# A change to a kernel

A Trainium2 kernel in raw Bass. Each change is traced through the code before it is run; then its result is given, and at the end why.

## The inputs

From the reference program:

~~~python
kernel_name = 'mk_seq_postln_d1_jaxref_r8_1ee1c7'
~~~

The reference program's inputs, by name, type and shape:

~~~text
L0_attn_x: float32 [16, 256, 128]
L0_attn_Wq: float32 [128, 128]
L0_attn_Wk: float32 [128, 128]
L0_attn_Wv: float32 [128, 128]
L0_attn_Wo: float32 [128, 128]
L0_attn_bo: float32 [128]
L0_ffn_ln1_g: float32 [128]
L0_ffn_ln1_b: float32 [128]
L0_ffn_ln2_g: float32 [128]
L0_ffn_ln2_b: float32 [128]
L0_ffn_wq: float32 [128, 128]
L0_ffn_bq: float32 [128]
L0_ffn_wk: float32 [128, 128]
L0_ffn_bk: float32 [128]
L0_ffn_wv: float32 [128, 128]
L0_ffn_bv: float32 [128]
L0_ffn_wo: float32 [128, 128]
L0_ffn_bo: float32 [128]
L0_ffn_gate_w: float32 [128, 8]
L0_ffn_gate_b: float32 [8]
L0_ffn_w1: float32 [8, 128, 512]
L0_ffn_b1: float32 [8, 512]
L0_ffn_w2: float32 [8, 512, 128]
L0_ffn_b2: float32 [8, 128]
~~~

## The kernel

This version passes the check below. Parts that the changes do not touch are left out, as marked.

~~~python
from contextlib import ExitStack
import concourse.bass as bass
from concourse import mybir
F32 = mybir.dt.float32
BF16 = mybir.dt.bfloat16
U32 = mybir.dt.uint32
I32 = mybir.dt.int32
ALU = mybir.AluOpType
ACT = mybir.ActivationFunctionType
AX = mybir.AxisListType
P = 128
B, S, D = 16, 256, 128
H, HD = 16, 8
HH = H // 2
BLK = S // P
JOBS = 2 * B
E, F = 8, 512
FC = F // P
TOK = B * S
TERMS = 3
PAIR_ROWS = 6 * HD
M_ROWS = PAIR_ROWS + TERMS
LOAD_DMAS = 4
UNITS = (6, 8)
LATE_O = (5, 4)
EPS = 1e-5
SCALE = HD ** -0.5
MASKED = -3.0e38
ROW = 2 * D + 4
TOKEN_AT = 2 * D
REGION = TOK + P
W_COLS = F + FC + D
TILES = TOK // P + E - 1
ONE_ONE = 0x3F803F80
NOWHERE = 1 << 20
def layer_of(job):
    return 0 if job < B else 1
def unit_base(job, layer):
    return job * (2 * UNITS[0]) if layer == 0 else job * (2 * UNITS[1]) - B * 2 * (UNITS[1] - UNITS[0])
def run_slots(eng, slot):
    for n in range(-3, 4):
        slot(n // 2, n % 2, n)
    with eng.Fori(2, 6) as i:
        for par in range(2):
            slot(i, par, 4 + par)
    for n in range(12, 20):
        slot(n // 2, n % 2, n)
    with eng.Fori(10, 14) as i:
        for par in range(2):
            slot(i, par, 20 + par)
    for n in range(28, 34):
        slot(n // 2, n % 2, n)
def run_tiles(eng, first, end, step):
    for t in range(first, 6):
        step(0, t)
    with eng.Fori(0, 5) as i:
        for t in range(6, 12):
            step(i, t)
    for t in range(36, end):
        step(0, t)
HOLDS = {}
def hold(eng, sem, value):
    eng.wait_ge(sem, value)
    if not isinstance(value, int):
        eng.sem_inc(HOLDS[eng.engine], 1)
def is_job(k):
    return 0 <= k < JOBS
def seq_postln_kernel(nc, x, Wq, Wk, Wv, Wo, bo, ln1_g, ln1_b, ln2_g, ln2_b, wq, bq, wk, bk, wv, bv,
                      wo, bo1, gate_w, gate_b, w1, b1, w2, b2, out):
    with ExitStack() as ctx:
        def sb(name, shape, dt=F32):
            return ctx.enter_context(nc.sbuf_tensor(name, shape, dt))
        def psum(name, shape):
            return ctx.enter_context(nc.psum_tensor(name, shape, F32))
        def sem(name):
            return ctx.enter_context(nc.semaphore(name))
        parts_dram = nc.dram_tensor("parts_dram", [2, 2 * TERMS, HD, H, S], BF16).ap()
        x1_dram = nc.dram_tensor("x1_dram", [B, S, D], F32).ap()
        rows_dram = nc.dram_tensor("rows_dram", [E * REGION + P, ROW], F32).ap()
# ... lines 80 to 142 left out
        base = sb("base", [P, E])
        at = sb("at", [P, BLK, E])
        slot_u = sb("slot_u", [P, 2, BLK], U32)
        pad_rows = sb("pad_rows", [P, ROW])
# ... lines 147 to 154 left out
        row_terms = sb("row_terms", [P, TILES, E])
        tile_e_i = sb("tile_e_i", [P, TILES], I32)
        tile_row_i = sb("tile_row_i", [P, TILES], I32)
        trow = sb("trow", [P, 6, ROW])
        tT = sb("tT", [P, 3, D])
# ... lines 160 to 183 left out
        x1_out = [sem(f"x1_out{p}") for p in range(2)]
        rows_out = [sem(f"rows_out{p}") for p in range(2)]
        pads_out = sem("pads_out")
        trow_in = [sem(f"trow_in{p}") for p in range(6)]
# ... lines 188 to 192 left out
        max_scored = sem("max_scored")
        max_reduced = sem("max_reduced")
        exp_scored = sem("exp_scored")
        exp_done = sem("exp_done")
        masked = sem("masked")
        pv_done = sem("pv_done")
        m_turned = sem("m_turned")
        m_step = sem("m_step")
        m_split = sem("m_split")
        m_rows_ready = sem("m_rows_ready")
        x_turned = sem("x_turned")
        xT_ready = sem("xT_ready")
        qk_scored = sem("qk_scored")
        qk_first = sem("qk_first")
        qk_rested = sem("qk_rested")
        qk_second = sem("qk_second")
        qk_split = sem("qk_split")
        v_scored = sem("v_scored")
        v_ready = sem("v_ready")
        acc_copied = sem("acc_copied")
        o_turned = sem("o_turned")
        den_inverted = sem("den_inverted")
        o_ready = sem("o_ready")
        oo_turned = sem("oo_turned")
        ooT_ready = sem("ooT_ready")
        projected = sem("projected")
        xb_ready = sem("xb_ready")
        y_ready = sem("y_ready")
        y_stats = sem("y_stats")
        y_moments = sem("y_moments")
        y_var = sem("y_var")
        y_rstd = sem("y_rstd")
        y_normed = sem("y_normed")
        in_stats = sem("in_stats")
        in_moments = sem("in_moments")
        in_var = sem("in_var")
        in_rstd = sem("in_rstd")
        xhat_ready = sem("xhat_ready")
        y_scaled = sem("y_scaled")
        y_gained = sem("y_gained")
        rows_ready = sem("rows_ready")
        hn_turned = sem("hn_turned")
        hnT_ready = sem("hnT_ready")
        gated = sem("gated")
        logits_read = sem("logits_read")
        route_step = sem("route_step")
        onehot_ready = sem("onehot_ready")
        ranked = sem("ranked")
        rank_step = sem("rank_step")
        base_moved = sem("base_moved")
        slots_ready = sem("slots_ready")
        plan_step = sem("plan_step")
        base_ready = sem("base_ready")
        plan_ready = sem("plan_ready")
        t_turned = sem("t_turned")
        tT_ready = sem("tT_ready")
        wt_ready = sem("wt_ready")
        resid_ready = sem("resid_ready")
        mid_scored = sem("mid_scored")
        midT_ready = sem("midT_ready")
        y_scored = sem("y_scored")
        z_ready = sem("z_ready")
        z_stats = sem("z_stats")
        z_moments = sem("z_moments")
        z_sd = sem("z_sd")
        z_rstd = sem("z_rstd")
        z_out = sem("z_out")
        for e in (nc.vector, nc.gpsimd, nc.sync):
            HOLDS[e.engine] = sem(f"holds{len(HOLDS) % 3}")
        ROUTE_STEPS = 3
        RANK_STEPS = 2
        N_CONSTS = 6 + 2 + 2 + 3 + 2 + 2
        CONST_STEPS = 19
        IDENT_STEPS = 3
        block = ctx.enter_context(nc.Block())
        def pad_regions(eng, experts):
            eng.wait_ge(base_ready, 1)
            for e in experts:
                at_row = eng.value_load(base_i[0:1, e:e + 1], min_val=0, max_val=E * REGION)
                eng.dma_start(rows_dram[bass.ds(at_row, P)], pad_rows[:]).then_inc(pads_out, 16)
        @block.sync
        def _(sp):
            def load_input(i, par, n, d):
                k, g, p = n + d, i + (par + d) // 2, (par + d) % 2
                if k >= 2:
                    hold(sp, x_turned, 2 * i + par + d - 1)
                if layer_of(k) == 0:
                    src = x[2 * g + p]
                else:
                    hold(sp, x1_out[p], 16 * (g - B // 2 + 1))
                    src = x1_dram[2 * g + p - B]
                sp.dma_start(xin[:, p], src.rearrange("(b p) f -> p b f", p=P)).then_inc(xin_in[p], 16)
            def load_residual(i, par, n):
                if n >= 2:
                    hold(sp, y_ready, 2 * i + par - 1)
                    if layer_of(n - 2) == 1:
                        hold(sp, rows_ready, 2 * i + par - 1 - B)
                if layer_of(n) == 0:
                    src = x[2 * i + par]
                else:
                    src = x1_dram[2 * i + par - B]
                sp.dma_start(xres[:, par], src.rearrange("(b p) f -> p b f", p=P)).then_inc(xres_in[par], 16)
            def store_parts(i, par, n, d):
                k, g, p = n + d, i + (par + d) // 2, (par + d) % 2
                hold(sp, qk_split, 2 * i + par + d + 1)
                if k >= 2:
                    for hf in range(2):
                        hold(sp, ops_in[2 * p + hf], 16 * LOAD_DMAS * g)
                sp.dma_start(parts_dram[p].rearrange("s d h t -> (d h) s t"), parts[:, p]).then_inc(parts_out[p], 16)
            def load_ops(i, par, n, d, hf):
                k, g, p = n + d, i + (par + d) // 2, (par + d) % 2
                r = 2 * p + hf
                hold(sp, parts_out[p], 16 * (g + 1))
                if k >= 2:
                    hold(sp, exp_scored, unit_base(2 * i + par + d - 2, layer_of(k - 2)) + (hf + 1) * UNITS[layer_of(k - 2)])
                else:
                    hold(sp, zeros_ready, 1)
                    hold(sp, consts_ready, CONST_STEPS)
                heads = slice(hf * HH, (hf + 1) * HH)
                to = 0
                for n_parts in (3, 2, 1):
                    src = parts_dram[p].rearrange("s d h t -> (s d) h t")
                    n_rows, apart = n_parts * HD, (2 * TERMS - n_parts) * HD
                    pair = bass.AP(src.tensor, src[0:1, heads].offset, [[H * S, n_rows], [apart * H * S, 2], [1, HH * S]])
                    sp.dma_start(qk_ops[to:to + n_rows, r].rearrange("p t h s -> p t (h s)"), pair).then_inc(ops_in[r], 16)
                    to += n_rows
                sp.dma_start(qk_ops[PAIR_ROWS:M_ROWS, r, 0].rearrange("s h t -> s (h t)"), zero_rows[:]).then_inc(ops_in[r], 16)
            def load_max(i, par, n, d, hf):
                g, p = i + (par + d) // 2, (par + d) % 2
                r = 2 * p + hf
                hold(sp, m_rows_ready, 2 * (2 * i + par + d) + hf + 1)
                sp.dma_start(qk_ops[PAIR_ROWS:M_ROWS, r, 0].rearrange("s h t -> s (h t)"), m_rows[:, hf]).then_inc(m_in[r], 16)
            def store_x1(i, par, n):
                g, p = i + (par - 1) // 2, (par - 1) % 2
                hold(sp, y_normed, 2 * i + par)
                sp.dma_start(x1_dram[2 * g + p].rearrange("(b p) f -> p b f", p=P), yn[:, p]).then_inc(x1_out[p], 16)
            load_input(-2, 1, -3, 3)
            for t, w in enumerate((Wq, Wk)):
                sp.dma_start(w_in[:, 0, t], w).then_inc(first_in, 16)
            load_input(-2, 1, -3, 4)
            sp.dma_start(w_in[:, 0, 2], Wv).then_inc(consts_in, 16)
            for t, w in enumerate((wq, wk, wv)):
                sp.dma_start(w_in[:, 1, t], w).then_inc(consts_in, 16)
            for l, w in enumerate((Wo, wo)):
                sp.dma_start(w_out[:, l], w).then_inc(consts_in, 16)
            sp.dma_start(bo_all[:, 0], bo.partition_broadcast(P)).then_inc(consts_in, 16)
            sp.dma_start(bo_all[:, 1], bo1.partition_broadcast(P)).then_inc(consts_in, 16)
            for t, v in enumerate((bq, bk)):
                sp.dma_start(bqk[:, t:t + 1], v.unsqueeze(1)).then_inc(consts_in, 16)
            for t, v in enumerate((ln1_g, ln1_b)):
                sp.dma_start(ln1[:, t:t + 1], v.unsqueeze(1)).then_inc(consts_in, 16)
# ... lines 344 to 367 left out
        def _(pe):
# ... lines 369 to 448 left out
            def turn_max(i, par, n, d, hf):
                job = 2 * i + par + d
                pe.wait_ge(m_split, 2 * job + hf + 1)
                if hf == 1:
                    pe.wait_ge(m_rows_ready, 2 * job + 1)
                else:
                    pe.wait_ge(v_ready, job + 1)
                nc.tensor.matmul(ps_mv[0:TERMS * HH * BLK, 0:P], m_parts[:].rearrange("p t h -> p (t h)"), ident_b[:],
                                 start=True, stop=True, skip_group_check=True).then_inc(m_turned, 1)
            def score_v(i, par, n):
                k, p = n + 1, (par + 1) % 2
                if k == 0:
                    pe.wait_ge(xT_ready, 1)
                else:
                    pe.wait_ge(m_rows_ready, 2 * (2 * i + par + 1))
                for blk in range(BLK):
                    last = nc.tensor.matmul(ps_mv[:, blk * P:(blk + 1) * P], xT[:, p, blk * P:(blk + 1) * P],
                                            w_in[:, layer_of(k), 2], start=True, stop=True, skip_group_check=True)
                last.then_inc(v_scored, 1)
# ... lines 468 to 483 left out
            def score_qk(i, par, n, t):
                k, p = n + 3, (par + 3) % 2
                if t == 0:
                    pe.wait_ge(xT_ready, 2 * i + par + 4)
                last = nc.tensor.matmul(ps_x[:, t * S:(t + 1) * S], w_in[:, layer_of(k), t], xT[:, p],
                                        start=True, stop=True, skip_group_check=True)
                if t == 1:
                    last.then_inc(qk_scored, 1)
            def turn_o(i, par, n, d, hf):
                job = 2 * i + par + d
                pe.wait_ge(acc_copied, 2 * job + hf + 1)
                for blk in range(BLK):
                    last = nc.tensor.transpose(ps_acc[hf][:, blk * P:(blk + 1) * P], oT[:, hf, blk * P:(blk + 1) * P], ident[:])
                last.then_inc(o_turned, 1)
            def turn_oo(i, par, n):
                pe.wait_ge(o_ready, 2 * (2 * i + par))
                for blk in range(BLK):
                    last = nc.tensor.transpose(ps_acc[1][:, blk * P:(blk + 1) * P], o[:, blk, :], ident[:])
                last.then_inc(oo_turned, 1)
            def project(i, par, n):
                pe.wait_ge(ooT_ready, 2 * i + par)
                for blk in range(BLK):
                    last = nc.tensor.matmul(ps_acc[1][:, blk * P:(blk + 1) * P], ooT[:, blk * P:(blk + 1) * P],
                                            w_out[:, layer_of(n - 1)], start=True, stop=True, skip_group_check=True)
                last.then_inc(projected, 1)
            def turn_hn(i, par, n):
                pe.wait_ge(rows_ready, 2 * i + par - 1 - B)
                if is_job(n + 2):
                    pe.wait_ge(qk_rested, 2 * i + par + 3)
                if n - 3 >= B:
                    pe.wait_ge(base_moved, 2 * i + par - 2 - B)
                for blk in range(BLK):
                    last = nc.tensor.transpose(ps_x[:, blk * P:(blk + 1) * P], rows[:, par, blk, 0:D], ident[:])
                last.then_inc(hn_turned, 1)
            def gate(i, par, n):
                pe.wait_ge(hnT_ready, 2 * i + par - 1 - B)
                for blk in range(BLK):
                    last = nc.tensor.matmul(ps_x[:, blk * E:(blk + 1) * E], hnT[:, blk * P:(blk + 1) * P], gate_w_sb[:],
                                            start=True, stop=True, skip_group_check=True)
                last.then_inc(gated, 1)
            def rank(i, par, n):
                pe.wait_ge(onehot_ready, 2 * i + par - 1 - B)
                if is_job(n + 3):
                    pe.wait_ge(qk_rested, 2 * i + par + 4)
                nc.tensor.matmul(ps_x[:, 0:BLK * E], below_b[:], onehot_b[:].rearrange("p b e -> p (b e)"),
                                 start=True, stop=False, skip_group_check=True)
                nc.tensor.matmul(ps_x[:, E:BLK * E], ones_b[:], onehot_b[:, 0], start=False, stop=True, skip_group_check=True)
                for blk in range(BLK):
                    last = nc.tensor.matmul(ps_x[:, BLK * E:(BLK + 1) * E], ones_b[:], onehot_b[:, blk],
                                            start=(blk == 0), stop=(blk == BLK - 1), skip_group_check=True)
                last.then_inc(ranked, 1)
            pe.wait_ge(consts_ready, IDENT_STEPS)
            pe.wait_ge(first_in, 32)
            def step(i, par, n, hf):
                units = max(UNITS[layer_of(k)] for k in (n, n + 1) if is_job(k)) if is_job(n) or is_job(n + 1) else 8
                for u in range(units):
                    if is_job(n + 1) and u < UNITS[layer_of(n + 1)]:
                        max_unit(i, par, n, hf, u)
                    late = (n, 0) if hf == 1 else (n - 1, 1)
                    if is_job(late[0]) and u in (0, 1):
                        d = late[0] - n
                        if u == 1:
                            probs_v(i, par, n, d, late[1], 3)
                        elif layer_of(late[0]) == 0:
                            probs_v(i, par, n, d, late[1], 2)
                    if is_job(n) and u < UNITS[layer_of(n)]:
                        exp_unit(i, par, n, hf, u)
                        early = {3: 0, 5: 1} if layer_of(n) == 0 else {3: 0, 5: 1, 7: 2}
                        if u in early:
                            probs_v(i, par, n, 0, hf, early[u])
                    if u == 2:
                        if hf == 0 and is_job(n):
                            turn_max(i, par, n, 0, 1)
                        if hf == 1 and is_job(n + 1):
                            turn_max(i, par, n, 1, 0)
                        if hf == 1 and is_job(n + 3):
                            turn_x(i, par, n)
                    if u == 2 and hf == 0 and is_job(n - 1):
                        turn_o(i, par, n, -1, 1)
                    if u == 3:
                        if hf == 0 and is_job(n + 1):
                            score_v(i, par, n)
                        if hf == 1 and is_job(n):
                            turn_o(i, par, n, 0, 0)
                    if u == 4 and hf == 0 and is_job(n - 2) and layer_of(n - 2) == 1:
                        turn_hn(i, par, n)
                    if u == LATE_O[n <= B] and hf == 0 and is_job(n - 1):
                        turn_oo(i, par, n)
                    if u == LATE_O[n <= B] + 1 and hf == 0 and is_job(n - 1):
                        project(i, par, n)
                    if u in (4, 5) and hf == 1 and is_job(n + 3):
                        score_qk(i, par, n, u - 4)
                    if u == 6 and hf == 0 and is_job(n - 2) and layer_of(n - 2) == 1:
                        gate(i, par, n)
                    if u == 7 and hf == 1 and is_job(n - 2) and layer_of(n - 2) == 1:
                        rank(i, par, n)
            def slot(i, par, n):
                if n == -1:
                    pe.wait_ge(consts_in, 16 * N_CONSTS)
                    pe.wait_ge(consts_ready, CONST_STEPS)
                step(i, par, n, 0)
                step(i, par, n, 1)
            run_slots(pe, slot)
            pe.wait_ge(biases_in, 16 * 2)
            pe.wait_ge(slots_ready, B)
            nc.tensor.transpose(ps_x[:, 0:E * FC], b1_in[:], ident[0:E * FC, 0:E * FC]).then_inc(b1_turned, 1)
            pe.wait_ge(biases_ready, 1)
            pe.wait_ge(plan_ready, 1)
            pe.wait_ge(experts_in, 16 * 2 * E)
            def turn_t(i, t):
                pe.wait_ge(trow_in[t % 6], 16 * (i + t // 6 + 1))
                if t >= 2:
                    pe.wait_ge(tT_ready, 6 * i + t - 1)
                nc.tensor.transpose((ps_x, ps_exp[1])[t % 2][:, 0:P], trow[:, t % 6, 0:D], ident[:]).then_inc(t_turned, 1)
            def mid_t(i, t):
                bank = (ps_max[0], ps_max[1], ps_exp[0])[t % 3]
                pe.wait_ge(tT_ready, 6 * i + t + 1)
                pe.wait_ge(wt_ready, 6 * i + t + 1)
                if t >= 3:
                    pe.wait_ge(midT_ready, 6 * i + t - 2)
                for c in range(FC):
                    last = nc.tensor.matmul(bank[:, c * P:(c + 1) * P], wt[:, t % 3, c * P:(c + 1) * P], tT[:, t % 3],
                                            start=True, stop=True, skip_group_check=True)
                last.then_inc(mid_scored, 1)
            def y_t(i, t, number):
                bank = (ps_mv, ps_acc[0], ps_acc[1])[t % 3]
                e = pe.value_load(tile_e_i[0:1, bass.ds(number, 1)], min_val=0, max_val=E - 1)
                pe.wait_ge(midT_ready, 6 * i + t + 1)
                if t >= 3:
                    pe.wait_ge(z_ready, 6 * i + t - 2)
                for c in range(FC):
                    last = nc.tensor.matmul(bank[:, 0:D], midT[:, t % 3, c * P:(c + 1) * P],
                                            w2_sb[:, bass.ds(e * F + c * D, D)], start=(c == 0), stop=(c == FC - 1),
                                            skip_group_check=True)
                last.then_inc(y_scored, 1)
            def expert_step(i, t):
                if t + 2 < TILES:
                    turn_t(i, t + 2)
                if 0 <= t + 1 < TILES:
                    mid_t(i, t + 1)
                if 0 <= t:
                    y_t(i, t, 6 * i + t)
            run_tiles(pe, -2, TILES, expert_step)
        @block.scalar
        def _(act):
            def exp_unit(i, par, n, hf, u):
                l = layer_of(n)
                job = 2 * i + par
                done = unit_base(job, l) + hf * UNITS[l] + u
                act.wait_ge(exp_scored, done + 1)
                if u == 0 and n >= 1:
                    act.wait_ge(pv_done, 2 * job - 2 + hf + 1)
                nc.scalar.activation(probs[:, hf, u], ps_exp[u % 2][:], ACT.Exp, scale=SCALE).then_inc(exp_done, 1)
            def load_expert(e):
                act.dma_start(w1_all[:, e * W_COLS:e * W_COLS + F], w1[e]).then_inc(experts_in, 16)
                act.dma_start(w2_sb[:, e * F:(e + 1) * F].rearrange("p (c h) -> p c h", c=FC),
                              w2[e].rearrange("(c p) h -> p c h", p=P)).then_inc(experts_in, 16)
            def copy_max(i, par, n, d, hf):
                k, g, p = n + d, i + (par + d) // 2, (par + d) % 2
                act.wait_ge(m_turned, 2 * (2 * i + par + d) + hf + 1)
                if k >= 1:
                    act.wait_ge(m_in[2 * ((p + 1) % 2) + hf], 16 * (g + p))
                nc.scalar.activation(m_rows[:, hf], ps_mv[0:TERMS * HH * BLK, 0:P],
                                     ACT.Copy).then_inc(m_rows_ready, 1)
            def copy_xT(i, par, n):
                k, p = n + 3, (par + 3) % 2
                job = 2 * i + par + 3
                act.wait_ge(x_turned, job + 1)
                if k >= 2:
                    act.wait_ge(v_scored, job - 1)
                if layer_of(k) == 0:
                    ins = nc.scalar.activation(xT[:, p], ps_x[:, 0:S], ACT.Copy)
                else:
                    ins = nc.scalar.activation(xT[:, p], ps_x[:, 0:S], ACT.Identity, bias=ln1[:, 1:2], scale=ln1[:, 0:1])
                ins.then_inc(xT_ready, 1)
            def first_qk(i, par, n):
                k, g, p = n + 3, i + (par + 3) // 2, (par + 3) % 2
                act.wait_ge(qk_scored, 2 * i + par + 4)
                if k >= 2:
                    act.wait_ge(parts_out[p], 16 * g)
                if layer_of(k) == 0:
                    ins = nc.scalar.activation(parts[:, p, 0:6:5], ps_x[:].rearrange("p (t s) -> p t s", t=2), ACT.Copy)
                else:
                    for t in range(2):
                        ins = nc.scalar.activation(parts[:, p, 5 * t], ps_x[:, t * S:(t + 1) * S], ACT.Identity,
                                                   bias=bqk[:, t:t + 1])
                ins.then_inc(qk_first, 1)
            def second_qk(i, par, n):
                p = (par + 3) % 2
                act.wait_ge(qk_rested, 2 * i + par + 4)
                nc.scalar.activation(parts[:, p, 1:5:3], rest[:], ACT.Copy).then_inc(qk_second, 1)
            def copy_acc(i, par, n, d, hf):
                k = n + d
                job = 2 * i + par + d
                act.wait_ge(pv_done, 2 * job + hf + 1)
                if k >= 1:
                    act.wait_ge(o_turned, 2 * job - 2 + hf + 1)
                nc.scalar.activation(oT[:, hf], ps_acc[hf][:, 0:S], ACT.Copy).then_inc(acc_copied, 1)
            def copy_ooT(i, par, n):
                act.wait_ge(oo_turned, 2 * i + par)
                if n >= 2:
                    act.wait_ge(projected, 2 * i + par - 1)
                nc.scalar.activation(ooT[:], ps_acc[1][:, 0:S], ACT.Copy).then_inc(ooT_ready, 1)
            def copy_hnT(i, par, n):
                act.wait_ge(hn_turned, 2 * i + par - 1 - B)
                if n - 3 >= B:
                    act.wait_ge(gated, 2 * i + par - 2 - B)
                nc.scalar.activation(hnT[:], ps_x[:, 0:S], ACT.Copy).then_inc(hnT_ready, 1)
# ... lines 692 to 717 left out
            def slot(i, par, n):
                if n == 0:
                    act.wait_ge(consts_in, 16 * N_CONSTS)
                step(i, par, n, 0)
                step(i, par, n, 1)
# ... lines 723 to 728 left out
            def relu_mid(i, t):
                bank = (ps_max[0], ps_max[1], ps_exp[0])[t % 3]
                act.wait_ge(mid_scored, 6 * i + t + 1)
                if t >= 3:
                    act.wait_ge(y_scored, 6 * i + t - 2)
                for c in range(FC):
                    ins = nc.scalar.activation(midT[:, t % 3, c * P:(c + 1) * P], bank[:, c * P:(c + 1) * P], ACT.Relu,
                                               bias=wt[:, t % 3, F + c:F + c + 1])
                ins.then_inc(midT_ready, 1)
            def copy_tT(i, t):
                act.wait_ge(t_turned, 6 * i + t + 1)
                if t >= 3:
                    act.wait_ge(mid_scored, 6 * i + t - 2)
                nc.scalar.activation(tT[:, t % 3], (ps_x, ps_exp[1])[t % 2][:, 0:P], ACT.Copy).then_inc(tT_ready, 1)
            def deviation_t(i, t):
                r = t % 3
                act.wait_ge(z_moments, 6 * i + t + 1)
                if t >= 3:
                    act.wait_ge(z_rstd, 6 * i + t - 2)
                nc.scalar.activation(zsd[:, r:r + 1], zmv[:, r, 1:2], ACT.Sqrt, bias=eps[:]).then_inc(z_sd, 1)
            def expert_step(i, t):
                if 0 <= t < TILES:
                    relu_mid(i, t)
                if t + 2 < TILES:
                    copy_tT(i, t + 2)
                if 0 <= t - 1:
                    deviation_t(i, t - 1)
            run_tiles(act, -2, TILES + 1, expert_step)
        @block.vector
        def _(dve):
# ... lines 759 to 806 left out
            def invert_denominators(i, par, n, d, hf):
                job = 2 * i + par + d
                dve.wait_ge(o_turned, 2 * job + hf + 1)
                heads = ps_acc[hf][:, 0:S].rearrange("p (b h c) -> p b h c", b=BLK, h=HH)
                nc.vector.reciprocal(rden[:, hf], heads[:, :, :, HD]).then_inc(den_inverted, 1)
            def scale_o(i, par, n, d, hf):
                k = n + d
                job = 2 * i + par + d
                heads = ps_acc[hf][:, 0:S].rearrange("p (b h c) -> p b h c", b=BLK, h=HH)
                dve.wait_ge(den_inverted, 2 * job + hf + 1)
                if hf == 0 and k >= 1:
                    dve.wait_ge(oo_turned, job)
                nc.vector.tensor_tensor(o[:, :, hf * HH * HD:(hf + 1) * HH * HD].rearrange("p b (h c) -> p b h c", h=HH),
                                        heads[:, :, :, 0:HD],
                                        rden[:, hf].unsqueeze(3).to_broadcast([P, BLK, HH, HD]),
                                        ALU.mult).then_inc(o_ready, 1)
            def add_residual(i, par, n):
                job = 2 * i + par - 1
                dve.wait_ge(projected, job + 1)
                dve.wait_ge(xb_ready, job + 1)
                if n >= 2:
                    if layer_of(n - 2) == 0:
                        dve.wait_ge(y_normed, job)
                    else:
                        dve.wait_ge(y_gained, job - B)
                nc.vector.tensor_tensor(y[:], ps_acc[1][:, 0:S].rearrange("p (b f) -> p b f", b=BLK), xb[:],
                                        ALU.add).then_inc(y_ready, 1)
            def y_statistics(i, par, n):
                job = 2 * i + par - 1
                dve.wait_ge(y_ready, job + 1)
                if n >= 2:
                    dve.wait_ge(y_moments, job)
                for blk in range(BLK):
                    ins = nc.vector.bn_stats(st_y[:, blk], y[:, blk])
                ins.then_inc(y_stats, 1)
            def y_mean_var(i, par, n):
                job = 2 * i + par - 1
                hold(dve, y_stats, job + 1)
                for blk in range(BLK):
                    ins = nc.vector.bn_aggr(mv_y[:, blk], st_y[:, blk])
                ins.then_inc(y_moments, 1)
            def normalise_y(i, par, n):
                g, p = i + (par - 1) // 2, (par - 1) % 2
                dve.wait_ge(y_rstd, 2 * i + par)
                if n >= 3:
                    dve.wait_ge(x1_out[p], 16 * g)
                for blk in range(BLK):
                    ins = nc.vector.tensor_scalar(yn[:, p, blk], y[:, blk], mv_y[:, blk, 0:1], rstd_y[:, blk:blk + 1],
                                                  ALU.subtract, ALU.mult)
                ins.then_inc(y_normed, 1)
            def input_statistics(i, par, n):
                k, p = n + 3, (par + 3) % 2
                job = 2 * i + par + 3 - B
                dve.wait_ge(xin_in[p], 16 * (i + (par + 3) // 2 + 1))
                if k > B:
                    dve.wait_ge(in_moments, job)
                for blk in range(BLK):
                    ins = nc.vector.bn_stats(st_in[:, blk], xin[:, p, blk])
                ins.then_inc(in_stats, 1)
            def input_mean_var(i, par, n):
                k = n + 3
                job = 2 * i + par + 3 - B
                if k > B:
                    dve.wait_ge(xhat_ready, job)
                hold(dve, in_stats, job + 1)
                for blk in range(BLK):
                    ins = nc.vector.bn_aggr(mv_in[:, blk], st_in[:, blk])
                ins.then_inc(in_moments, 1)
            def route(i, par, n, step):
                job = 2 * i + par - 2 - B
                if step == 0:
# ... lines 878 to 880 left out
                    nc.vector.tensor_tensor(logits[:], ps_x[:, 0:BLK * E].rearrange("p (b e) -> p b e", b=BLK),
                                            gate_b_all[:].unsqueeze(1).to_broadcast([P, BLK, E]), ALU.add).then_inc(logits_read, 1)
                    return
                if step == 1:
                    dve.wait_ge(logits_read, job + 1)
# ... lines 886 to 901 left out
            def place(i, par, n, step):
                job = 2 * i + par - 3 - B
                p = (par - 3) % 2
                if step == 0:
                    dve.wait_ge(ranked, job + 1)
                    if n - 4 >= B:
                        dve.wait_ge(base_moved, job)
                    nc.vector.tensor_tensor(at[:], ps_x[:, 0:BLK * E].rearrange("p (b e) -> p b e", b=BLK),
                                            base[:].unsqueeze(1).to_broadcast([P, BLK, E]), ALU.add).then_inc(rank_step, 1)
                if step == 1:
                    dve.wait_ge(rank_step, RANK_STEPS * job + 1)
                    nc.vector.tensor_tensor(at[:], at[:], onehot_b[:], ALU.mult).then_inc(rank_step, 1)
                    nc.vector.tensor_tensor(base[:], base[:], ps_x[:, BLK * E:(BLK + 1) * E], ALU.add).then_inc(base_moved, 1)
                if step == 2:
                    dve.wait_ge(rank_step, RANK_STEPS * job + 2)
                    if n - 5 >= B:
                        dve.wait_ge(rows_out[p], 32 * (i + (par - 3) // 2 - B // 2))
                    with nc.allow_low_precision(reason="whole numbers, one of them not zero"):
                        nc.vector.tensor_reduce(slot_u[:, p], at[:], AX.X, ALU.add).then_inc(slots_ready, 1)
            for r in range(4):
                nc.vector.memset(q_ops[:, r].rearrange("p h s -> p (h s)").bitcast(U32), 0)
            nc.vector.memset(v_aug[:], 0.0).then_inc(zeros_ready, 1)
            dve.wait_ge(zeros_ready, 1)
            for a in range(2):
                ins = nc.vector.memset(v_aug[:, :, :, a:H:2, 16 * a + HD:16 * a + HD + 1].rearrange("p j b h c -> p (j b) h c"), 1.0)
            ins.then_inc(zeros_ready, 1)
            def step(i, par, n, hf):
                routed = is_job(n - 2) and layer_of(n - 2) == 1
                for u in range(8):
                    if u < 3 and hf == 0 and is_job(n - 3) and layer_of(n - 3) == 1:
                        place(i, par, n, u)
                    if is_job(n + 1) and u < UNITS[layer_of(n + 1)]:
                        reduce_unit(i, par, n, hf, u)
                    if hf == 0:
                        if u == 0 and is_job(n + 3) and layer_of(n + 3) == 1:
                            input_statistics(i, par, n)
                        if u == 1 and is_job(n + 3) and layer_of(n + 3) == 1:
                            input_mean_var(i, par, n)
                        if u == LATE_O[n <= B] - 2 and is_job(n - 1):
                            invert_denominators(i, par, n, -1, 1)
                        if u == LATE_O[n <= B] - 1 and is_job(n - 1):
                            scale_o(i, par, n, -1, 1)
                        if u == 4 and is_job(n + 1):
                            copy_v(i, par, n)
                        if u == 7 and routed:
                            route(i, par, n, 0)
                    else:
                        if u == 0 and is_job(n - 1):
                            add_residual(i, par, n)
                        if u == 1 and is_job(n - 1):
                            y_statistics(i, par, n)
                        if u == 2 and is_job(n - 1):
                            y_mean_var(i, par, n)
                        if u == 4 and is_job(n):
                            invert_denominators(i, par, n, 0, 0)
                        if u == 5 and is_job(n):
                            scale_o(i, par, n, 0, 0)
                        if u == 5 and is_job(n - 1) and layer_of(n - 1) == 0:
                            normalise_y(i, par, n)
                        if u == 6 and is_job(n + 3):
                            rest_qk(i, par, n)
                        if u < 4 and routed:
                            route(i, par, n, u + 1)
            def slot(i, par, n):
                if n == 0:
                    dve.wait_ge(consts_in, 16 * N_CONSTS)
                    dve.wait_ge(consts_ready, CONST_STEPS)
                step(i, par, n, 0)
                step(i, par, n, 1)
            run_slots(dve, slot)
            for t in range(3):
                place((JOBS + 2) // 2, 0, JOBS + 2, t)
            plan = [0]
            def chained(ins):
                ins.then_inc(plan_step, 1)
                plan[0] += 1
                dve.wait_ge(plan_step, plan[0])
            dve.wait_ge(slots_ready, B)
            per_tile = [P, TILES, E]
            nc.vector.tensor_copy(base_i[:], base[:]).then_inc(base_ready, 1)
            chained(nc.vector.scalar_tensor_tensor(out=count_i[:], in0=base[:], scalar=float(P - 1), in1=region_at[:],
                                                   op0=ALU.add, op1=ALU.subtract))
            chained(nc.vector.tensor_scalar(count_i[:], count_i[:], 7, None, ALU.arith_shift_right))
            chained(nc.vector.tensor_copy(ends[:, 0], count_i[:]))
            nc.vector.tensor_scalar(passed_rows[:], ends[:, 0], -float(P), float(REGION), ALU.mult, ALU.add)
            for t, by in enumerate((1, 2, 4)):
                nc.vector.tensor_copy(ends[:, t + 1, 0:by], ends[:, t, 0:by])
                chained(nc.vector.tensor_tensor(ends[:, t + 1, by:E], ends[:, t, by:E], ends[:, t, 0:E - by], ALU.add))
            chained(nc.vector.tensor_tensor(past[:], tile_no[:], ends[:, 3].unsqueeze(1).to_broadcast(per_tile), ALU.is_ge))
            nc.vector.tensor_reduce(tile_e[:], past[:], AX.X, ALU.add)
            chained(nc.vector.tensor_tensor(row_terms[:], past[:], passed_rows[:].unsqueeze(1).to_broadcast(per_tile), ALU.mult))
            nc.vector.tensor_scalar(tile_e_i[:], tile_e[:], float(E - 1), None, ALU.min)
            chained(nc.vector.tensor_reduce(tile_row[:], row_terms[:], AX.X, ALU.add))
            chained(nc.vector.scalar_tensor_tensor(out=tile_row[:], in0=tile_no[:, :, 0], scalar=float(P), in1=tile_row[:],
                                                   op0=ALU.mult, op1=ALU.add))
            nc.vector.tensor_scalar(tile_row_i[:], tile_row[:], float(E * REGION), None, ALU.min).then_inc(plan_ready, 1)
            def pick_expert(i, t, number):
                e = dve.value_load(tile_e_i[0:1, bass.ds(number, 1)], min_val=0, max_val=E - 1)
                if t >= 3:
                    dve.wait_ge(midT_ready, 6 * i + t - 2)
                    dve.wait_ge(resid_ready, 6 * i + t - 2)
                nc.vector.tensor_copy(wt[:, t % 3], w1_all[:, bass.ds(e * W_COLS, W_COLS)]).then_inc(wt_ready, 1)
            def add_t(i, t):
                dve.wait_ge(y_scored, 6 * i + t + 1)
                dve.wait_ge(resid_ready, 6 * i + t + 1)
                if t >= 3:
                    dve.wait_ge(z_out, 6 * i + t - 2)
                nc.vector.tensor_tensor(z[:, t % 3], (ps_mv, ps_acc[0], ps_acc[1])[t % 3][:, 0:D], resid[:, t % 3],
                                        ALU.add).then_inc(z_ready, 1)
            def statistics_t(i, t):
                dve.wait_ge(z_ready, 6 * i + t + 1)
                if t >= 3:
                    dve.wait_ge(z_moments, 6 * i + t - 2)
                nc.vector.bn_stats(zst[:, t % 3], z[:, t % 3]).then_inc(z_stats, 1)
            def mean_var_t(i, t):
                hold(dve, z_stats, 6 * i + t + 1)
                nc.vector.bn_aggr(zmv[:, t % 3], zst[:, t % 3]).then_inc(z_moments, 1)
            def invert_t(i, t):
                r = t % 3
                dve.wait_ge(z_sd, 6 * i + t + 1)
                if t >= 3:
                    dve.wait_ge(z_out, 6 * i + t - 2)
                nc.vector.reciprocal(zrstd[:, r:r + 1], zsd[:, r:r + 1]).then_inc(z_rstd, 1)
            def out_t(i, t):
                r = t % 3
                dve.wait_ge(z_rstd, 6 * i + t + 1)
                if t >= 3:
                    dve.wait_ge(out_out[r], 16 * (2 * i + t // 3))
                nc.vector.tensor_scalar(zout[:, r], z[:, r], zmv[:, r, 0:1], zrstd[:, r:r + 1],
                                        ALU.subtract, ALU.mult).then_inc(z_out, 1)
            dve.wait_ge(biases_ready, 1)
            dve.wait_ge(experts_in, 16 * 2 * E)
            def expert_step(i, t):
                if 0 <= t - 1 < TILES:
                    add_t(i, t - 1)
                if 0 <= t - 2:
                    invert_t(i, t - 2)
                if 0 <= t - 1 < TILES:
                    statistics_t(i, t - 1)
                if 0 <= t - 2:
                    out_t(i, t - 2)
                if 0 <= t - 1 < TILES:
                    mean_var_t(i, t - 1)
                if t + 2 < TILES:
                    pick_expert(i, t + 2, 6 * i + t + 2)
            run_tiles(dve, -2, TILES + 2, expert_step)
        @block.gpsimd
        def _(pool):
            def mask_unit(i, par, n, hf, u):
                done = unit_base(2 * i + par, 0) + hf * UNITS[0] + u
                hold(pool, exp_done, done + 1)
                if u % 3 < 2:
                    v = probs[:, hf, u].rearrange("p (a s) -> p a s", a=2)[:, :, 0:P]
                    pattern = [[0, 2], [1, P]]
                else:
                    v = probs[:, hf, u].rearrange("p (a s) -> p a s", a=4)
                    pattern = [[0, 4], [1, P]]
                nc.gpsimd.affine_select(out=v, in_=v, compare_op=ALU.is_ge, fill=zero_fill, base=0, pattern=pattern,
                                        channel_multiplier=-1).then_inc(masked, 1)
            def split_max(i, par, n, d, hf):
                k = n + d
                job = 2 * i + par + d
                half = 2 * job + hf
                l = layer_of(k)
                src = negmax[:, hf].rearrange("p h b -> p (h b)")
                hold(pool, max_reduced, unit_base(job, l) + (hf + 1) * UNITS[l])
                if not (k == 0 and hf == 0):
                    hold(pool, m_turned, half)
                nc.gpsimd.tensor_copy(m_parts[:, 0], src).then_inc(m_step, 1)
                hold(pool, m_step, 3 * half + 1)
                nc.gpsimd.tensor_tensor(m_rest[:], src, m_parts[:, 0], ALU.subtract).then_inc(m_step, 1)
                hold(pool, m_step, 3 * half + 2)
                nc.gpsimd.tensor_copy(m_parts[:, 1], m_rest[:]).then_inc(m_step, 1)
                hold(pool, m_step, 3 * half + 3)
                nc.gpsimd.tensor_tensor(m_parts[:, 2], m_rest[:], m_parts[:, 1], ALU.subtract).then_inc(m_split, 1)
            def third_qk(i, par, n):
                p = (par + 2) % 2
                hold(pool, qk_second, 2 * i + par + 3)
                nc.gpsimd.tensor_tensor(parts[:, p, 2:4], rest[:], parts[:, p, 1:5:3], ALU.subtract).then_inc(qk_split, 1)
            def add_bias(i, par, n):
                hold(pool, xres_in[par], 16 * (i + 1))
                if n >= 1:
                    hold(pool, y_ready, 2 * i + par)
                nc.gpsimd.tensor_tensor(xb[:], xres[:, par], bo_all[:, layer_of(n)].unsqueeze(1).to_broadcast([P, BLK, D]),
                                        ALU.add).then_inc(xb_ready, 1)
            def y_deviation(i, par, n):
                job = 2 * i + par - 1
                hold(pool, y_moments, job + 1)
                if n - 2 >= B:
                    hold(pool, rows_ready, job - B)
                nc.gpsimd.tensor_scalar(ve_y[:], mv_y[:, :, 1], EPS, None, ALU.add).then_inc(y_var, 1)
                hold(pool, y_var, job + 1)
                nc.gpsimd.tensor_tensor(rstd_y[:], ve_y[:], minus_half[:], ALU.pow).then_inc(y_rstd, 1)
# ... lines 1095 to 1108 left out
            def make_rows(i, par, n):
# ... lines 1110 to 1112 left out
                if n - 3 >= B:
                    hold(pool, rows_out[p], 32 * (g - B // 2))
                nc.gpsimd.tensor_tensor(rows[:, p, :, D:2 * D], y[:], xres[:, p], ALU.add)
                nc.gpsimd.tensor_copy(rows[:, p, :, TOKEN_AT].bitcast(I32), token_no[:])
# ... lines 1117 to 1128 left out
            def scatter_rows(i, par, n):
                p = (par - 3) % 2
                hold(pool, slots_ready, 2 * i + par - 2 - B)
                for blk in range(BLK):
                    nc.gpsimd.indirect_dma_start(
                        out=rows_dram, out_offset=bass.IndirectOffsetOnAxis(ap=slot_u[:, p, blk:blk + 1], axis=0),
                        in_=rows[:, p, blk, :], in_offset=None).then_inc(rows_out[p], 16)
            n_const = [0]
            def made(ins):
                ins.then_inc(consts_ready, 1)
                n_const[0] += 1
                hold(pool, consts_ready, n_const[0])
# ... lines 1141 to 1149 left out
                made(nc.gpsimd.memset(k_ops[:, r].rearrange("p h s -> p (h s)").bitcast(U32), ONE_ONE))
            made(nc.gpsimd.memset(minus_half[:], -0.5))
            made(nc.gpsimd.memset(eps[:], EPS))
            made(nc.gpsimd.iota(rev[:], [[-1, E]], base=E, channel_multiplier=0, allow_small_or_imprecise_dtypes=True))
            made(nc.gpsimd.iota(region_at[:], [[REGION, E]], base=0, channel_multiplier=0, allow_small_or_imprecise_dtypes=True))
            made(nc.gpsimd.tensor_copy(base[:], region_at[:]))
            made(nc.gpsimd.iota(token_no[:], [[P, BLK]], base=0, channel_multiplier=1, allow_small_or_imprecise_dtypes=True))
            made(nc.gpsimd.iota(tile_no[:], [[1, TILES], [0, E]], base=0, channel_multiplier=0, allow_small_or_imprecise_dtypes=True))
            made(nc.gpsimd.memset(pad_rows[:], 0.0))
            made(nc.gpsimd.iota(pad_rows[:, TOKEN_AT:TOKEN_AT + 1].bitcast(I32), [[0, 1]], base=NOWHERE, channel_multiplier=0))
            assert n_const[0] == CONST_STEPS
            nc.gpsimd.dma_start(b1_in[:], b1.rearrange("e (c f) -> (e c) f", f=P)).then_inc(biases_in, 16)
            nc.gpsimd.dma_start(b2_all[:], b2.partition_broadcast(P)).then_inc(biases_in, 16)
            zero_fill = nc.gpsimd.to_reg(0.0)
            for r in range(2):
                nc.gpsimd.memset(rows[:, r, :, TOKEN_AT:ROW], 0.0)
            def step(i, par, n, hf):
                for u in range(8):
                    if u == 0:
                        if hf == 0 and is_job(n):
                            split_max(i, par, n, 0, 1)
                        if hf == 1 and is_job(n + 1):
                            split_max(i, par, n, 1, 0)
                    if u == 1 and hf == 0 and is_job(n + 2):
                        third_qk(i, par, n)
                    if is_job(n) and layer_of(n) == 0 and u < UNITS[0]:
                        mask_unit(i, par, n, hf, u)
                    if u == 2 and hf == 1 and is_job(n - 1):
                        y_deviation(i, par, n)
                    if u == 3 and hf == 1 and is_job(n):
                        add_bias(i, par, n)
                    if u == 4 and hf == 1 and is_job(n - 1) and layer_of(n - 1) == 1:
                        make_rows(i, par, n)
                    if u == 4 and hf == 0 and is_job(n + 3) and layer_of(n + 3) == 1:
                        normalise_input(i, par, n)
                    if u == 3 and hf == 0 and is_job(n - 3) and layer_of(n - 3) == 1:
                        scatter_rows(i, par, n)
            def slot(i, par, n):
                if n == 0:
                    hold(pool, consts_in, 16 * N_CONSTS)
                step(i, par, n, 0)
                step(i, par, n, 1)
            run_slots(pool, slot)
            scatter_rows((JOBS + 2) // 2, 0, JOBS + 2)
            def add_b2(i, t):
                hold(pool, wt_ready, 6 * i + t + 1)
                hold(pool, trow_in[t % 6], 16 * (i + t // 6 + 1))
                if t >= 3:
                    hold(pool, z_ready, 6 * i + t - 2)
                if t >= 6:
                    hold(pool, out_out[t % 3], 16 * (2 * i + t // 3 - 1))
                nc.gpsimd.tensor_copy(tokens[:, t % 6], trow[:, t % 6, TOKEN_AT:TOKEN_AT + 1].bitcast(U32))
                nc.gpsimd.tensor_tensor(resid[:, t % 3], trow[:, t % 6, D:2 * D], wt[:, t % 3, F + FC:W_COLS],
                                        ALU.add).then_inc(resid_ready, 1)
            def scatter_t(i, t):
                r = t % 3
                hold(pool, resid_ready, 6 * i + t + 1)
                hold(pool, z_out, 6 * i + t + 1)
                nc.gpsimd.indirect_dma_start(
                    out=out_rows, out_offset=bass.IndirectOffsetOnAxis(ap=tokens[:, t % 6], axis=0),
                    in_=zout[:, r], in_offset=None, bounds_check=TOK - 1, oob_is_err=False).then_inc(out_out[r], 16)
            def expert_step(i, t):
                if t + 1 < TILES:
                    add_b2(i, t + 1)
                if 0 <= t - 2:
                    scatter_t(i, t - 2)
            run_tiles(pool, -1, TILES + 2, expert_step)
            for r in range(3):
                hold(pool, out_out[r], 16 * TILES // 3)
        @block.sync
        def _(sp):
            pad_regions(sp, range(0, E, 2))
            sp.dma_start(rows_dram[E * REGION:E * REGION + P], pad_rows[:]).then_inc(pads_out, 16)
            sp.wait_ge(plan_ready, 1)
            for p in range(2):
                sp.wait_ge(rows_out[p], 16 * B)
            sp.wait_ge(pads_out, 16 * (E + 1))
            def load_t(i, t):
                at_row = sp.value_load(tile_row_i[0:1, bass.ds(6 * i + t, 1)], min_val=0, max_val=E * REGION)
                if t >= 6:
                    hold(sp, t_turned, 6 * i + t - 5)
                    hold(sp, resid_ready, 6 * i + t - 5)
                sp.dma_start(trow[:, t % 6], rows_dram[bass.ds(at_row, P)]).then_inc(trow_in[t % 6], 16)
            run_tiles(sp, 0, TILES, load_t)
_INS = ['L0_attn_x', 'L0_attn_Wq', 'L0_attn_Wk', 'L0_attn_Wv', 'L0_attn_Wo', 'L0_attn_bo', 'L0_ffn_ln1_g', 'L0_ffn_ln1_b',
        'L0_ffn_ln2_g', 'L0_ffn_ln2_b', 'L0_ffn_wq', 'L0_ffn_bq', 'L0_ffn_wk', 'L0_ffn_bk', 'L0_ffn_wv', 'L0_ffn_bv',
        'L0_ffn_wo', 'L0_ffn_bo', 'L0_ffn_gate_w', 'L0_ffn_gate_b', 'L0_ffn_w1', 'L0_ffn_b1', 'L0_ffn_w2', 'L0_ffn_b2']
_FEATURE_MAJOR = ('L0_attn_Wq', 'L0_attn_Wk', 'L0_ffn_wq', 'L0_ffn_bq', 'L0_ffn_wk', 'L0_ffn_bk')
_OUTS = [((16, 256, 128), 'float32')]
def kernel(**inputs):
    import numpy as _np
    import concourse.bacc as _bacc
    from concourse import mybir as _mybir
    from concourse.bass_utils import run_bass_kernel_spmd as _run
    nc = _bacc.Bacc("TRN2", target_bir_lowering=False, num_devices=1)
    arrays, args = {}, []
    for name in _INS:
        a = _np.asarray(inputs[name])
        if name in _FEATURE_MAJOR:
            a = a.reshape(*a.shape[:-1], H, HD).swapaxes(-1, -2).reshape(a.shape)
        a = _np.ascontiguousarray(a)
        arrays[f"in_{name}_dram"] = a
        args.append(nc.dram_tensor(f"in_{name}_dram", a.shape, _mybir.dt.from_np(a.dtype), kind="ExternalInput").ap())
    for i, (shape, dtype) in enumerate(_OUTS):
        dt = _mybir.dt.from_np(_np.dtype(dtype))
        args.append(nc.dram_tensor(f"out_{i}_dram", shape, dt, kind="ExternalOutput").ap())
    seq_postln_kernel(nc, *args)
    r = _run(nc, [arrays], core_ids=[0])
    got = tuple(r.results[0][f"out_{i}_dram"] for i in range(len(_OUTS)))
    return got[0]
~~~

## The check

Each version is built for the chip and then run in the instruction-level simulator with its race detector on. The run must end, and the outputs must be finite and agree with the reference within bounds. A version can fail by a data race, a semaphore race, a deadlock, NaN or inf, wrong values, a read of memory that it has not written, or a refusal by the build. The simulator fills memory that was never written with NaN and refuses most reads of bytes that still belong to an earlier tile.

## Change 1, to the kernel above

~~~diff
--- before.py
+++ after.py
@@ -1222,7 +1222,7 @@
             sp.dma_start(rows_dram[E * REGION:E * REGION + P], pad_rows[:]).then_inc(pads_out, 16)
             sp.wait_ge(plan_ready, 1)
             for p in range(2):
-                sp.wait_ge(rows_out[p], 16 * B)
+                sp.wait_ge(rows_out[p], 16 * B - 32)
             sp.wait_ge(pads_out, 16 * (E + 1))
             def load_t(i, t):
                 at_row = sp.value_load(tile_row_i[0:1, bass.ds(6 * i + t, 1)], min_val=0, max_val=E * REGION)
~~~

### Trace

1. The diff has one hunk, in the second `@block.sync` body. The wait `sp.wait_ge(rows_out[p], 16 * B)` becomes `sp.wait_ge(rows_out[p], 16 * B - 32)`, for p = 0 and 1. It touches semaphores `rows_out0` and `rows_out1`, and through them the DRAM tensor `rows_dram` that `load_t` reads. No shape, bank or buffer changes.

2. Who increments `rows_out[p]`? `scatter_rows` does, with `for blk in range(BLK)` and `.then_inc(rows_out[p], 16)`. BLK = 256/128 = 2, so each job adds 32. Scatters run where `layer_of(n - 3) == 1`, which is jobs 16 to 31, n = 19 to 34. Parity p = (par - 3) % 2 gives eight jobs per parity. The total is 8 * 32 = 256 = 16 * B with B = 16. The old value was therefore the full total; the new value is 224, reached when seven of the eight jobs per parity have landed.

3. Which job is dropped? For p = 1 it is job 31, issued by the call `scatter_rows((JOBS + 2) // 2, 0, JOBS + 2)`: i = 17, par = 0, p = (0 - 3) % 2 = 1. For p = 0 it is job 30, at n = 33, par = 1, p = (1 - 3) % 2 = 0. Each writes two blocks of 128 rows of `rows_dram` through `slot_u[:, p, blk:blk + 1]`.

4. Can increments of the last job meet the 224? `place` step 2 has `if n - 5 >= B: dve.wait_ge(rows_out[p], 32 * (i + (par - 3) // 2 - B // 2))`. For n = 34, i = 17, par = 0: (−3)//2 = −2, so 32 * (17 − 2 − 8) = 224. For n = 33, i = 16, par = 1: (−2)//2 = −1, giving 32 * 7 = 224. The scatter of job 31 holds `slots_ready` at 2*17 + 0 − 2 − 16 = 16, which `place` raises only after that 224. Job 30 is gated likewise. So 224 means exactly the first seven jobs landed, and the wait itself is unambiguous.

5. Does another wait on sync cover the last scatters? `sp.wait_ge(plan_ready, 1)` comes from the vector engine. The vector path before it has `dve.wait_ge(slots_ready, B)`, meaning 16 slot computations are done, then the plan arithmetic. `slots_ready` precedes the scatter of job 31; it does not follow it. `plan_step` increments are vector only. So `plan_ready` says nothing about completion of the last scatters.

6. Does `pads_out` cover it? The total 16 * (E + 1) = 144 is nine DMAs: four by sync, one tail, and four elsewhere in the omitted lines through `pad_regions`. `pad_regions` waits only `base_ready`, which is vector's copy of `base`. If the odd experts are on the Activation queue, nothing there waits for `rows_out`. If they were on gpsimd, they would sit after the issue of the last scatter at best; that case is left open here. The Activation case leaves completion of the scatter uncovered.

7. What does `load_t` read? `sp.dma_start(trow[:, t % 6], rows_dram[bass.ds(at_row, P)])` with `at_row` from `tile_row_i`. The first trips t = 0 to 5 have no hold before them (`if t >= 6`). Later trips hold `t_turned` and `resid_ready`, which come from consumption of the tiles. Every expert region is read up to its count rounded up to 128, so job 30 and 31 rows, placed at the ends of the regions, are read somewhere in the 39 tiles (32 + 7).

8. Could a pool chain order the later reads? `add_b2` issues on gpsimd after the scatter was issued, and `resid_ready` then reaches sync. Issue before is not completion, and the first trips t = 0 to 5 have no such hold before them. No printed wait on `rows_out` at 256 remains anywhere: `make_rows` holds 32 * (g − 8), at most 224 for the last job.

9. Does timing rescue the values? The plan takes about a dozen dependent vector instructions and the pads must land, several microseconds after `slots_ready` reaches 16; the last scatter may well have landed in time. The values might be right. With the race detector on, the DRAM write by the last scatter and the DRAM read by `load_t` still lack an ordering edge. Might the detector ignore dynamic addresses? The scatter covers all of `rows_dram` as `out`, and the read has a runtime start, so overlap holds for whole-tensor tracking and for the actual rows alike.

10. Deadlock is excluded, since the threshold only fell. The semaphore is only incremented, with the 224 phase gated as in step 4. The forecast is an unordered write and read of `rows_dram`, reported before any output comparison; stale or NaN rows are the less likely first symptom.

Verdict before the run: it fails with a data race (chance of passing: 10 in 100).

### Result

The version failed with a data race.

~~~text
RaceCondition: Single-core race (core 0)
READ(rows_dram) without proper synchronization with prior op WRITE(rows_dram) that updates rows_out0 to 240, but this READ only waited on rows_out0 >= 224. Both are SDMA packets (numbered per (queue, engine) ring, over the whole run, in the order their producers registered them): prior is packet #30 on SWDGE queue 0 (qPoolDynamic) engine 0; current is packets on HWDGE queue of SP (qSPDynamicHW) engines 0,1,2,3,4,5,6,7,8,9,10,11,12,13,14,15 (#461 on engine 0): different DMA queues, and nothing but a waited semaphore orders packets across queues. Remedy: wait the earlier DMA's semaphore before i [cut]
Prior Instruction I-10932 :  PL DMACopy out=[dt.float32@rows_dram_set:[[260, 33920], [1, 260]]] in=[dt.float32@rows_set:[[1040, 128], [1, 260]], dt.uint32@slot_u_set:[[4, 128], [1, 1]], R[Pool_last_index_10930]] queue=qPoolDynamic mode=Copy oob_is_err=True cce_op=AluOpType.bypass single_packet=False ant_dge_precooked=False  update:S[rows_out0]+=16
Current Instruction I-11334 :  SP DMACopy out=[dt.float32@trow_set+1300:[[1560, 128], [1, 260]], R64[SP_bcreg0_lo:SP_bcreg0_hi]] in=[dt.float32@rows_dram_set:R[SP_tmp_11332][[260, 128], [1, 260]], R64[SP_bcreg0_lo:SP_bcreg0_hi]] queue=qSPDynamicHW mode=Copy oob_is_err=True cce_op=AluOpType.bypass single_packet=False ant_dge_precooked=True  update:S[trow_in5]+=16
~~~

## Why change 1 failed

Another version passed the same check. Against the failing version:

~~~diff
--- before.py
+++ after.py
@@ -265,6 +265,9 @@
         CONST_STEPS = 19
         IDENT_STEPS = 3
         block = ctx.enter_context(nc.Block())
+        def planned(eng, at, min_val, max_val):
+            return nc.values_load(at, engines=(eng.engine,), min_val=min_val, max_val=max_val,
+                                  skip_runtime_bounds_check_because="the plan clamps it")
         def pad_regions(eng, experts):
             eng.wait_ge(base_ready, 1)
             for e in experts:
@@ -607,7 +610,7 @@
                 last.then_inc(mid_scored, 1)
             def y_t(i, t, number):
                 bank = (ps_mv, ps_acc[0], ps_acc[1])[t % 3]
-                e = pe.value_load(tile_e_i[0:1, bass.ds(number, 1)], min_val=0, max_val=E - 1)
+                e = planned(pe, tile_e_i[0:1, bass.ds(number, 1)], min_val=0, max_val=E - 1)
                 pe.wait_ge(midT_ready, 6 * i + t + 1)
                 if t >= 3:
                     pe.wait_ge(z_ready, 6 * i + t - 2)
@@ -996,7 +999,7 @@
                                                    op0=ALU.mult, op1=ALU.add))
             nc.vector.tensor_scalar(tile_row_i[:], tile_row[:], float(E * REGION), None, ALU.min).then_inc(plan_ready, 1)
             def pick_expert(i, t, number):
-                e = dve.value_load(tile_e_i[0:1, bass.ds(number, 1)], min_val=0, max_val=E - 1)
+                e = planned(dve, tile_e_i[0:1, bass.ds(number, 1)], min_val=0, max_val=E - 1)
                 if t >= 3:
                     dve.wait_ge(midT_ready, 6 * i + t - 2)
                     dve.wait_ge(resid_ready, 6 * i + t - 2)
@@ -1222,10 +1225,10 @@
             sp.dma_start(rows_dram[E * REGION:E * REGION + P], pad_rows[:]).then_inc(pads_out, 16)
             sp.wait_ge(plan_ready, 1)
             for p in range(2):
-                sp.wait_ge(rows_out[p], 16 * B - 32)
+                sp.wait_ge(rows_out[p], 16 * B)
             sp.wait_ge(pads_out, 16 * (E + 1))
             def load_t(i, t):
-                at_row = sp.value_load(tile_row_i[0:1, bass.ds(6 * i + t, 1)], min_val=0, max_val=E * REGION)
+                at_row = planned(sp, tile_row_i[0:1, bass.ds(6 * i + t, 1)], min_val=0, max_val=E * REGION)
                 if t >= 6:
                     hold(sp, t_turned, 6 * i + t - 5)
                     hold(sp, resid_ready, 6 * i + t - 5)
~~~

`scatter_rows` adds 16 per block to `rows_out[p]`. Two blocks for each of eight jobs give 256 = 16 * B per parity.

The changed `sp.wait_ge(rows_out[p], 16 * B - 32)` returns at 224, when seven jobs have landed. The first block of job 30 then raises `rows_out0` to 240. That is the message's prior I-10932, which writes `rows_dram` from `rows`. The current I-11334 reads `rows_dram` into `trow` at offset 1300 = 5 * 260, slot 5 (likely t = 5), having waited only for 224.

`plan_ready` does not help. It follows `slots_ready`, which is raised before the last scatters are issued. The later holds on `t_turned` and `resid_ready` concern consumed tiles, and `pads_out` counts other DMAs.

The deciding rule is in the message ("nothing but a waited semaphore orders packets across queues") and in the Trainium skill's DMA page, which makes the full completion count the only ordering.

The repair's `sp.wait_ge(rows_out[p], 16 * B)` restores that order, so it is a cure. The kernel before the change had the same line. The `planned` wrapper, whose call in `load_t` is in the same hunk, adds no wait in its printed body and so does not order these DMAs.

By that page a chip is exposed too: a tile could be loaded before its rows land. Whether the timing would show it is not run.

The trace in hindsight. Steps 2 to 5 decided it. The total of 256 against 224, the seven earlier jobs per parity, and `plan_ready` resting on `slots_ready` all recount correctly, and 240 is the first of the two missing increments. 

Step 9's "several microseconds" was a guess about timing, and the verdict did not need it. Step 6 rested on left-out lines for the odd experts. Step 8's "at most 224" for `make_rows` rested on a `g` that is not printed.

The result settles step 9's doubt whether the detector follows reads at runtime addresses: I-11334 has a register start and was reported. It does not show why slot 5 is named rather than slot 0.

To carry over. When a wait threshold on a DMA semaphore is lowered, count every increment up to the last writer of the buffer and check whether any other wait depends on completion of the dropped DMAs, not on a step before they were issued.
